# A change to a kernel

A Trainium2 kernel in raw Bass. Each change is traced through the code before it is run; then its result is given, and at the end why.

## The inputs

From the reference program:

~~~python
kernel_name = 'mk_hybrid_d2_jaxref_r8_86de9d'
~~~

The reference program's inputs, by name, type and shape:

~~~text
L0_attn_a_input_tensor: float32 [1, 2048, 128]
L0_attn_a_in_proj_w: float32 [512, 128]
L0_attn_a_conv_w: float32 [256, 4]
L0_attn_a_conv_b: float32 [256]
L0_attn_a_x_proj_w: float32 [40, 256]
L0_attn_a_dt_proj_w: float32 [256, 8]
L0_attn_a_dt_proj_b: float32 [256]
L0_attn_a_A_log: float32 [256, 16]
L0_attn_a_D: float32 [256]
L0_attn_a_out_proj_w: float32 [128, 256]
L0_attn_a_norm_w: float32 [128]
L0_attn_a_ffn_w1: float32 [512, 128]
L0_attn_a_ffn_b1: float32 [512]
L0_attn_a_ffn_w2: float32 [128, 512]
L0_attn_a_ffn_b2: float32 [128]
L0_attn_a_ffn_norm_w: float32 [128]
L0_attn_b_g_ln: float32 [128]
L0_attn_b_Wq: float32 [128, 128]
L0_attn_b_Wkv: float32 [128, 256]
L0_attn_b_Wo: float32 [128, 128]
L0_ffn_Wg: float32 [8, 128]
L0_ffn_W1: float32 [8, 256, 128]
L0_ffn_b1: float32 [8, 256]
L0_ffn_W2: float32 [8, 256, 128]
L0_ffn_b2: float32 [8, 256]
L0_ffn_W3: float32 [8, 128, 256]
L0_ffn_b3: float32 [8, 128]
L1_attn_a_W_in: float32 [128, 512]
L1_attn_a_conv_w: float32 [256, 4]
L1_attn_a_conv_b: float32 [256]
L1_attn_a_W_x: float32 [256, 40]
L1_attn_a_W_dt: float32 [8, 256]
L1_attn_a_b_dt: float32 [256]
L1_attn_a_A_log: float32 [256, 16]
L1_attn_a_D: float32 [256]
L1_attn_a_W_out: float32 [256, 128]
L1_attn_b_w_in: float32 [384, 128]
L1_attn_b_w_out: float32 [128, 128]
L1_ffn_qweights: int32 [6, 128, 128]
L1_ffn_scales: float32 [6, 128, 8]
L1_ffn_biases: float32 [6, 128]
L1_ffn_lora_a: float32 [6, 32, 128]
L1_ffn_lora_b: float32 [6, 128, 32]
L1_ffn_ln_gamma: float32 [3, 128]
L1_ffn_ln_beta: float32 [3, 128]
~~~

## The kernel

This version passes the check below. Parts that the changes do not touch are left out, as marked.

~~~python
from contextlib import ExitStack, contextmanager
import concourse.bass as bass
import numpy as np
from concourse import mybir
F32 = mybir.dt.float32
BF16 = mybir.dt.bfloat16
I32 = mybir.dt.int32
ALU = mybir.AluOpType
ACT = mybir.ActivationFunctionType
AX = mybir.AxisListType
ds = bass.ds
P = 128
TOK = 2048
NT = TOK // P
CH = 512
NC = TOK // CH
TPC = CH // P
D_IN = 256
NH2 = D_IN // P
NS = 16
RANK = 8
XDBL = RANK + 2 * NS
CONV = 4
# ... lines 24 to 29 stand in the diff
EF = 256
NEF = EF // P
HEADS = 16
DH = P // HEADS
PAIRS = SPL * SPL * DH
ALIBI = 12
NEG = -1e30
QL = 6
LORA = 32
SB = P // HEADS
class Memory:
    count = 0
    def __init__(self, nc, ctx, tag):
        self.nc, self.ctx, self.tag = nc, ctx, tag
    def name(self, n):
        Memory.count += 1
        return f"{self.tag}_{n}_{Memory.count}"
    def sb(self, n, shape, dt=F32):
        return self.ctx.enter_context(self.nc.sbuf_tensor(self.name(n), list(shape), dt))
    def ps(self, n, shape, dt=F32):
        return self.ctx.enter_context(self.nc.psum_tensor(self.name(n), list(shape), dt))
    def sem(self, n):
        return self.nc.alloc_semaphore(self.name(n))
@contextmanager
def fresh_semaphores(nc):
    before = nc.snapshot_sems()
    yield
    nc.clear_and_free_semaphores(nc.allocated_since(before))
    nc.all_engine_barrier()
def tile(i):
    return slice(i * P, (i + 1) * P)
def chunk(c):
    return slice(c * CH, (c + 1) * CH)
# ... lines 63 to 75 left out
    for dst, src, sem in loads:
        eng.dma_start(dst[tuple(slice(None) for _ in dst.shape)], src).then_inc(sem, 16)
class LayerNorm:
    def __init__(self, m, g, x, xn, xT=None, turned=None, rounds=1, w=None, first=0, last=NC):
        self.g, self.x, self.xn, self.xT, self.turned, self.rounds, self.w = g, x, xn, xT, turned, rounds, w
        self.first, self.last = first, last
# ... lines 82 to 89 left out
    def at(self, c, r):
# ... lines 91 to 93 left out
    def spread(self, dve, c, r=0):
# ... lines 95 to 97 left out
        if r:
            dve.wait_ge(self.normed, TPC * (self.at(c, r - 1) + 1))
        for j in range(TPC):
            dve.bn_stats(self.bn[:, TPC * c + j, :], src[:, TPC * c + j, :]).then_inc(self.stats_done, 1)
    def moments(self, dve, c, r=0):
        if not self.here(c):
            return
        done = TPC * self.at(c, r)
# ... lines 106 to 114 left out
    def power(self, pool, c, r=0):
        if not self.here(c):
            return
        pool.wait_ge(self.var_ready, self.at(c, r) + 1)
# ... lines 119 to 121 left out
    def normalise(self, dve, c, r=0):
# ... lines 123 to 125 left out
        dve.wait_ge(self.rstd_ready, self.at(c, r) + 1)
        for i in range(TPC * c, TPC * (c + 1)):
            dve.tensor_scalar(self.xn[:, i, :], src[:, i, :], self.mean_var[:, i, 0:1], self.rstd[:, i:i + 1],
                              ALU.subtract, ALU.mult).then_inc(self.normed, 1)
    def turn(self, pe, c):
        if c >= 2:
            pe.wait_ge(self.copied, c - 1)
        for j in range(TPC):
            if self.here(c):
                pe.wait_ge(self.normed, TPC * self.at(c, self.rounds - 1) + j + 1)
            last = pe.transpose(self.turned[:, c % 2, tile(j)], self.xn[:, TPC * c + j, :], self.g["ident"][:, :])
        last.then_inc(self.turned_ready, 1)
    def copy(self, act, c):
        if self.w is not None and c == 0:
            act.wait_ge(self.w.loaded, self.w.full)
        act.wait_ge(self.turned_ready, c + 1)
        act.activation(self.xT[:, chunk(c)], self.turned[:, c % 2, :], ACT.Identity,
                       scale=1.0 if self.w is None else self.w["gain"][:, 0:1]).then_inc(self.copied, 1)
def keep_warm(pe, bank, g, columns, n):
    for _ in range(n):
        pe.matmul(bank, g["ident"][:, :], columns, start=True, stop=True)
def mamba(nc, g, w, tag, x, xn, finish, normed, loads=()):
    with ExitStack() as ctx:
        m = Memory(nc, ctx, tag)
        gate = m.sb("gate", [P, NH2, TOK])
        u = m.sb("u", [P, NH2, TOK])
        with ExitStack() as inner:
            mi = Memory(nc, inner, tag)
            delta = mi.sb("delta", [P, NH2, TOK])
            du = mi.sb("du", [P, NH2, TOK])
            bc3 = mi.sb("bc3", [SPL * 2 * NS, TOK], BF16)
# ... lines 157 to 164 stand in the diff
    with ExitStack() as ctx:
        m = Memory(nc, ctx, tag)
        with ExitStack() as early:
            me = Memory(nc, early, tag + "in")
            xT = me.sb("xT", [P, TOK])
            raw = me.sb("raw", [P, NH2, CONV - 1 + TOK])
            xd = me.sb("xd", [P, TOK])
            rest = me.sb("rest", [XDBL, 2, CH])
            parts = me.sb("parts", [XDBL, SPL, 2, CH], BF16)
        c_rows = [m.sb(f"c_rows{s}", [P, SCT]) for s in range(2)]
        b_rows = [m.sb(f"b_rows{s}", [P, CH]) for s in range(2)]
        part = [m.sb(f"part{s}", [P, CH]) for s in range(2)]
        decay = [m.sb(f"decay{s}", [P, SCT]) for s in range(2)]
        read = [m.sb(f"read{s}", [P, SCT]) for s in range(2)]
# ... lines 179 to 185 stand in the diff
            me = Memory(nc, early, tag + "in")
            acc = me.ps("acc", [P, RING, CH])
            turned = me.ps("turned", [P, 2, CH])
        drive = m.ps("drive", [P, NH2, SCT])
        psy = m.ps("psy", [P, NH2, SCT])
        norm = LayerNorm(m, g, x, xn, xT, turned, first=normed)
        made = m.sem("made")
        raw_copied = m.sem("raw_copied")
        padded = m.sem("padded")
        own_tap = m.sem("own_tap")
        conv = m.sem("conv")
        u_ready = m.sem("u_ready")
        xd_ready = m.sem("xd_ready")
        gate_ready = m.sem("gate_ready")
        delta_ready = m.sem("delta_ready")
        du_ready = m.sem("du_ready")
        a_exp = m.sem("a_exp")
        chain = m.sem("chain")
        split_0 = m.sem("split_0")
        split_1 = m.sem("split_1")
        split_2 = m.sem("split_2")
        rest_ready = m.sem("rest_ready")
        stacked = [m.sem(f"stacked{s}") for s in range(2)]
        c_stored = [m.sem(f"c_stored{k}") for k in range(NSC)]
        b_turned = m.sem("b_turned")
        b_copied = m.sem("b_copied")
        du_turned = m.sem("du_turned")
        du_copied = m.sem("du_copied")
        rows_spread = m.sem("rows_spread")
        c_loaded = [m.sem(f"c_loaded{s}") for s in range(2)]
        b_loaded = [m.sem(f"b_loaded{s}") for s in range(2)]
        decay_ready = m.sem("decay_ready")
        drive_ready = m.sem("drive_ready")
# ... lines 219 to 224 stand in the diff
        read_ready = m.sem("read_ready")
        summed = m.sem("summed")
        gated = m.sem("gated")
# ... lines 228 to 234 stand in the diff
        for s in range(NC + 1):
            items += [("u", s, h) for h in range(NH2) if s < NC]
            items += [("xd", s - 2, 0)] if s >= 2 else []
            items += [("gate", s - 1, h) for h in range(NH2) if s >= 1]
        TAIL = len(items)
        items += [("dt", 0, 0), ("dt", 0, 1), ("xd", NC - 1, 0)]
        items += [("dt", c, h) for c in range(1, NC) for h in range(NH2)]
        bank_of = [k % RING for k in range(TAIL)] + [0, 1, 6, 2, 3, 4, 5, 6, 7]
        reader = {"u": raw_copied, "xd": xd_ready, "dt": delta_ready, "gate": gate_ready}
        def at_bank(b):
            return acc[:, b, :] if b < RING else turned[:, b - RING, :]
        def bank(what, c, h=0):
            return at_bank(bank_of[items.index((what, c, h))])
        def reads(what, c, h):
            return c + 1 if what == "xd" else NH2 * c + h + 1
        def tap(c, k, h):
            return NH2 * ((CONV - 1) * c + k) + h + 1
        def product_made(what, c, h=0):
# ... lines 253 to 258 stand in the diff
            return (NH2 * q + h) % 3
        @block.tensor
        def _(pe):
# ... lines 262 to 277 stand in the diff
                if what == "u" and h == 0:
                    norm.turn(pe, c)
                before = [j for j in range(k) if bank_of[j] == bank_of[k]]
                if before:
                    what0, c0, h0 = items[before[-1]]
                    pe.wait_ge(reader[what0], reads(what0, c0, h0))
                elif k >= TAIL:
                    pe.wait_ge(norm.copied, NC)
                if what == "u" or what == "gate":
                    if h == 0:
                        pe.wait_ge(norm.copied, c + 1)
                    wt = w["in_T"][:, tile((what == "gate") * NH2 + h)]
                    pe.matmul(bank(what, c, h), wt, xT[:, chunk(c)], start=True, stop=True).then_inc(made, 1)
                elif what == "xd":
                    pe.wait_ge(u_ready, NH2 * (c + 1))
                    for half_ in range(NH2):
                        last = pe.matmul(bank("xd", c), w["x_T"][:, half_, :], u[:, half_, chunk(c)],
                                         start=half_ == 0, stop=half_ == NH2 - 1)
                    last.then_inc(made, 1)
                else:
                    pe.wait_ge(xd_ready, c + 1)
                    if (c, h) == (NC - 1, 1):
                        pe.wait_ge(b_copied, 1)
                    pe.matmul(bank("dt", c, h), w["dt_T"][:, tile(h)], xd[:, chunk(c)],
                              start=True, stop=True).then_inc(made, 1)
            def rows(q):
                if q % NS == 0:
                    for s in range(2):
                        pe.wait_ge(stacked[s], 16 * SPL * (q // NS + 1))
# ... lines 307 to 322 stand in the diff
                for h in range(NH2):
                    for b in range(NB):
                        pe.matmul(psy[:, h, chunk(b)], diag_d[:, h, :], u[:, h, time(NS * k, b * CH, (b + 1) * CH)],
                                  start=True, stop=False, skip_group_check=True)
            def sum_states(q):
                for h in range(NH2):
                    pe.wait_ge(read_ready, NH2 * q + h + 1)
                    for b in range(NB):
                        last = pe.matmul(psy[:, h, chunk(b)], g["ident"][:, :], read[h][:, chunk(b)],
                                         start=False, stop=q % NS == NS - 1, skip_group_check=True)
                    last.then_inc(summed, 1)
# ... lines 334 to 351 stand in the diff
            skip(0)
# ... lines 353 to 358 stand in the diff
                    skip(q // NS)
                sum_states(q)
        @block.scalar
        def _(act):
            def softplus(c):
                for h in range(NH2):
                    act.wait_ge(made, product_made("dt", c, h))
                    act.activation(delta[:, h, chunk(c)], bank("dt", c, h), ACT.Softplus,
                                   bias=w["dt_b"][:, h:h + 1]).then_inc(delta_ready, 1)
            act.wait_ge(w.loaded, w.full)
            act.activation(neg_a[:, :, :], w["a_log"][:, :, :], ACT.Exp).then_inc(a_exp, 1)
            for s in range(NC + 2):
                if 2 <= s < NC + 2:
                    c = s - 2
                    for h in range(NH2):
                        act.wait_ge(conv, tap(c, CONV - 2, h))
                        act.activation(u[:, h, chunk(c)], u[:, h, chunk(c)], ACT.Silu).then_inc(u_ready, 1)
                if s < NC:
                    norm.copy(act, s)
                    for h in range(NH2):
                        act.wait_ge(made, product_made("u", s, h))
                        act.activation(raw[:, h, CONV - 1 + s * CH:CONV - 1 + (s + 1) * CH], bank("u", s, h),
                                       ACT.Copy).then_inc(raw_copied, 1)
                if 2 <= s < NC + 1:
                    c = s - 2
                    act.wait_ge(made, product_made("xd", c))
                    act.activation(xd[:, chunk(c)], bank("xd", c), ACT.Copy).then_inc(xd_ready, 1)
                if 1 <= s <= NC:
                    c = s - 1
                    for h in range(NH2):
                        act.wait_ge(made, product_made("gate", c, h))
                        act.activation(gate[:, h, chunk(c)], bank("gate", c, h), ACT.Silu).then_inc(gate_ready, 1)
            for c in range(NC):
                softplus(c)
# ... lines 393 to 399 stand in the diff
            def exps(q, h):
                if NH2 * q + h == 2:
                    for s in range(2):
                        act.wait_ge(stacked[s], STACKED)
                if NH2 * q + h >= 3:
                    act.wait_ge(scanned, NH2 * q + h - 2)
                act.activation(decay[half(q, h)][:, :], delta[:, h, time(q)], ACT.Exp,
                               scale=neg_a[:, h, q % NS:q % NS + 1]).then_inc(decay_ready, 1)
            def carry_over(q, h):
                if q >= 0 and q // NS + 1 < NSC:
                    act.wait_ge(scanned, NH2 * q + h + 1)
                    act.activation(carry[:, h, q % NS:q % NS + 1], state[half(q, h)][:, SCT - 1:SCT], ACT.Copy).then_inc(carried, 1)
            act.wait_ge(delta_ready, NH2 * NC)
            for q in range(STEPS):
                exps(q, 0)
                if q == 0:
                    act.wait_ge(b_copied, 1)
                    diagonals(0)
# ... lines 418 to 426 stand in the diff
        @block.vector
        def _(dve):
            links = [0]
            def link(ins):
                links[0] += 1
                ins.then_inc(chain, 1)
                dve.wait_ge(chain, links[0])
            dve.memset(raw[:, :, 0:CONV - 1], 0.0).then_inc(padded, 1)
            dve.memset(carry[:, :, :], 0.0).then_inc(cleared, 1)
            norm.stats(dve, 0)
            for s in range(NC + 1):
                if s + 1 < NC:
                    norm.stats(dve, s + 1)
                if s < NC:
                    norm.normalise(dve, s)
                if s == 0:
                    dve.wait_ge(padded, 1)
                    dve.wait_ge(w.loaded, w.full)
                    dve.wait_ge(a_exp, 1)
                    link(dve.tensor_scalar(neg_a[:, :, :], neg_a[:, :, :], -1.0, None, ALU.mult))
                    for h in range(NH2):
                        link(dve.tensor_scalar(diag_d[:, h, :], g["ident"][:, :], w["d"][:, h:h + 1], None, ALU.mult))
                if 1 <= s <= NC:
                    c = s - 1
                    for h in range(NH2):
                        dve.wait_ge(raw_copied, NH2 * c + h + 1)
                        dve.tensor_scalar(u[:, h, chunk(c)], raw[:, h, CONV - 1 + c * CH:CONV - 1 + (c + 1) * CH],
                                          w["conv_w"][:, h, CONV - 1:CONV], w["conv_b"][:, h:h + 1],
                                          ALU.mult, ALU.add).then_inc(own_tap, 1)
                    dve.wait_ge(own_tap, NH2 * (c + 1))
                    for k in range(CONV - 1):
                        for h in range(NH2):
                            if k:
                                dve.wait_ge(conv, tap(c, k - 1, h))
                            dve.scalar_tensor_tensor(u[:, h, chunk(c)], raw[:, h, k + c * CH:k + (c + 1) * CH],
                                                     w["conv_w"][:, h, k:k + 1], u[:, h, chunk(c)],
                                                     ALU.mult, ALU.add).then_inc(conv, 1)
            def times_u(c):
                dve.wait_ge(delta_ready, NH2 * (c + 1))
# ... lines 466 to 477 stand in the diff
                        dve.wait_ge(split_2, NC)
                        dve.wait_ge(c_stored[1], 16 * NB)
                    if NH2 * q + h == 2:
                        for s in range(2):
                            dve.wait_ge(stacked[s], STACKED)
                    if NH2 * q + h >= 3:
                        dve.wait_ge(carried, min(NH2 * q + h - 2, NH2 * NS * (NSC - 1)))
# ... lines 485 to 490 stand in the diff
                    if NH2 * q + h >= 3:
                        dve.wait_ge(read_ready, NH2 * q + h - 2)
                    dve.tensor_tensor_scan(state[half(q, h)][:, :], decay[half(q, h)][:, :], drive[:, h, :],
                                           carry[:, h, q % NS:q % NS + 1], ALU.mult, ALU.add).then_inc(scanned, 1)
            def times_gate(k):
                for h in range(NH2):
                    dve.wait_ge(summed, NS * NH2 * (k + 1) - (NH2 - 1 - h))
# ... lines 498 to 515 stand in the diff
                if q % NS == 0:
                    times_gate(q // NS - 1)
            times_gate(NSC - 1)
        @block.gpsimd
        def _(pool):
            def split_rows(c):
                pool.wait_ge(xd_ready, c + 1)
                if c >= 2:
                    pool.wait_ge(stacked[c % 2], 16 * SPL * (c // 2))
                pool.tensor_copy(parts[:, 0, c % 2, :], xd[0:XDBL, chunk(c)]).then_inc(split_0, 1)
                pool.wait_ge(split_0, c + 1)
                pool.tensor_tensor(rest[:, c % 2, :], xd[0:XDBL, chunk(c)], parts[:, 0, c % 2, :], ALU.subtract).then_inc(rest_ready, 1)
                pool.wait_ge(rest_ready, c + 1)
                pool.tensor_copy(parts[:, 1, c % 2, :], rest[:, c % 2, :]).then_inc(split_1, 1)
                pool.wait_ge(split_1, c + 1)
                pool.tensor_tensor(parts[:, 2, c % 2, :], rest[:, c % 2, :], parts[:, 1, c % 2, :],
                                   ALU.subtract).then_inc(split_2, 1)
            def make_part(q):
                pool.wait_ge(b_loaded[q % 2], 16 * (q // 2 + 1))
                if q % NS == 0:
# ... lines 536 to 542 stand in the diff
                if s + 1 < NC:
                    norm.power(pool, s + 1)
                if 2 <= s:
                    split_rows(s - 2)
            make_part(0)
            for k in range(NSC):
                pool.wait_ge(c_stored[k], 16 * NB)
            pool.wait_ge(b_copied, 1)
            for q in range(STEPS):
                if q + 1 < STEPS:
                    make_part(q + 1)
                for h in range(NH2):
                    pool.wait_ge(scanned, NH2 * q + h + 1)
                    if h == 0:
                        pool.wait_ge(c_loaded[q % 2], 16 * (q // 2 + 1))
                    if q:
                        pool.wait_ge(summed, NH2 * (q - 1) + h + 1)
                    pool.tensor_tensor(read[h][:, :], state[half(q, h)][:, :], c_rows[q % 2][:, :], ALU.mult).then_inc(read_ready, 1)
        @block.sync
        def _(sp):
            def row(n, q, first):
                return bc_dram[n:n + 1, time(q, first)].broadcast_to([P, SCT - first])
            def load_rows(q):
                if q % NS == 0:
# ... lines 567 to 573 stand in the diff
            start_loads(sp, loads)
            for c in range(NC):
                if c == NC - 1:
                    sp.wait_ge(made, product_made("gate", NC - 1, 1))
                    sp.wait_ge(conv, tap(NC - 1, CONV - 2, 1))
                    load_rows(0)
                    load_rows(1)
                sp.wait_ge(xd_ready, c + 1)
                sp.dma_start(bc_dram[:, chunk(c)], xd[RANK:XDBL, chunk(c)]).then_inc(c_stored[c // NB], 16)
                sp.wait_ge(split_2, c + 1)
                for s in range(SPL):
                    sp.dma_start(bc3[2 * NS * s:2 * NS * (s + 1), chunk(c)],
                                 parts[RANK:XDBL, s, c % 2, :]).then_inc(stacked[c % 2], 16)
            for q in range(2, STEPS):
                load_rows(q)
def mamba_out_add(nc, g, w, tag, x, xn, gated, raw, eff_all, bias3):
    with ExitStack() as ctx:
        m = Memory(nc, ctx, tag)
        parts = m.sb("parts", [QL // 2, SPL, P], BF16)
        rest = m.sb("rest", [QL // 2, P])
        lora = m.sb("lora", [P, QL, P])
        acc = m.ps("acc", [P, NC, CH])
        psl = m.ps("psl", [P, 2, CH])
        unread = m.ps("unread", [P, CH])
        summed = m.sem("summed")
        added = m.sem("added")
        rest_ready = m.sem("rest_ready")
        scaled = m.sem("scaled")
        lora_copied = m.sem("lora_copied")
# ... lines 603 to 615 left out
        def _(pe):
# ... lines 617 to 621 left out
            for c in range(NC):
                for j in range(TPC):
                    for h in range(NH2):
                        last = pe.matmul(acc[:, c, tile(j)], gated[:, h, tile(TPC * c + j)], w["out_T"][:, h, :],
# ... lines 626 to 629 left out
        def _(dve):
            for c in range(NC):
                dve.wait_ge(summed, c + 1)
                xc = x[:, TPC * c:TPC * (c + 1), :]
                dve.tensor_tensor(xc, acc[:, c, :].rearrange("p (j f) -> p j f", f=P), xc, ALU.add).then_inc(added, 1)
# ... lines 635 to 639 left out
        def _(act):
            act.wait_ge(lora_ready, 1)
            for k in range(2):
                act.activation(lora[:, half * k:half * (k + 1), :], psl[:, k, 0:half * P].rearrange("p (m f) -> p m f", f=P),
                               ACT.Copy).then_inc(lora_copied, 1)
        @block.gpsimd
        def _(pool):
            def scale():
# ... lines 648 to 650 left out
                pool.tensor_scalar(eff_all[:, :, :], eff_all[:, :, :], 1.0 / 7.5, -1.0, ALU.mult, ALU.add).then_inc(scaled, 1)
                pool.wait_ge(scaled, 2)
                pool.tensor_tensor(eff_all[:, :, :], eff_all[:, :, :], raw["scale_T"][:, :, :], ALU.mult).then_inc(scaled, 1)
# ... lines 654 to 672 left out
def mamba_out_ffn(nc, g, w_out, w, tag, x, xn, gated):
    with ExitStack() as ctx:
# ... lines 675 to 702 left out
        def _(pe):
# ... lines 704 to 711 left out
            def turn(c):
                if c:
                    pe.wait_ge(hT_ready, c)
                for j in range(TPC):
                    pe.wait_ge(h_ready, TPC * c + j + 1)
                    last = pe.transpose(pst[:, tile(j)], hm[:, TPC * c + j, :], g["ident"][:, :])
# ... lines 718 to 742 left out
        def _(act):
            def turned(c):
# ... lines 745 to 747 left out
                act.activation(hT[:, :], pst[:, :], ACT.Copy).then_inc(hT_ready, 1)
            act.wait_ge(w.loaded, w.full)
            for c in range(NC):
                if c == 0:
                    turned(0)
# ... lines 753 to 757 left out
                if c + 1 < NC:
                    turned(c + 1)
# ... lines 760 to 767 left out
        def _(dve):
# ... lines 769 to 774 left out
            def rms_of_r():
                link(dve.tensor_tensor(sq[:, :, :], r[:, :, :], r[:, :, :], ALU.mult))
                link(dve.tensor_reduce(ms[:, :], sq[:, :, :], AX.X, ALU.add))
                dve.tensor_scalar(ms[:, :], ms[:, :], 1.0 / P, 1e-12, ALU.mult, ALU.add).then_inc(ms_ready, 1)
                norms[0] += 1
                dve.wait_ge(rms_ready, norms[0])
            def first(c):
# ... lines 782 to 786 left out
                for j in range(TPC):
                    dve.scalar_tensor_tensor(hm[:, TPC * c + j, :], r[:, j, :], rms[:, j:j + 1], w["norm_w"][:, :],
                                             ALU.mult, ALU.mult).then_inc(h_ready, 1)
                dve.wait_ge(h_ready, TPC * (c + 1))
            def second(c):
# ... lines 792 to 796 left out
                for j in range(TPC):
                    link(dve.scalar_tensor_tensor(r[:, j, :], r[:, j, :], rms[:, j:j + 1], w["ffn_norm_w"][:, :],
                                                  ALU.mult, ALU.mult))
# ... lines 800 to 812 left out
def moe(nc, g, w, tag, x, xn, next_rounds):
    with ExitStack() as ctx:
# ... lines 815 to 836 left out
        with ExitStack() as early:
            me = Memory(nc, early, tag + "ln")
            turned = me.ps("turned", [P, 2, CH])
            psl = me.ps("psl", [P, CH])[:, 0:NT * NE].rearrange("p (i e) -> p i e", e=NE)
        norm = LayerNorm(m, g, x, xn, xT, turned, first=NC - 1)
# ... lines 842 to 869 left out
        def _(pe):
            pe.sem_inc(hid_free, SL)
            def tokens(c):
                return chunk(c)
# ... lines 874 to 891 left out
            def turn_weights(c):
                if c >= 2:
                    pe.wait_ge(comb_copied, c - 1)
                for j in range(TPC):
                    last = pe.transpose(psp[:, c % 2, tile(j)], is0[:, TPC * c + j, :], g["ident"][:, :])
                last.then_inc(comb_turned, 1)
            def turn(c):
                pe.wait_ge(o_free, c + 2)
                pe.wait_ge(added, c + 1)
                for j in range(TPC):
                    last = pe.transpose(pst[:, tile(j)], oT[:, tile(j)], g["ident"][:, :])
# ... lines 903 to 941 left out
        def _(act):
# ... lines 943 to 949 left out
            def tail(c, more):
# ... lines 951 to 954 left out
                act.activation(oT[:, :], pso[:, :], ACT.Copy).then_inc(o_free, 1)
# ... lines 956 to 960 left out
            for k in range(K):
# ... lines 962 to 967 left out
                if k in (11, 13):
                    for c in range(k - 11, k - 9):
                        act.wait_ge(comb_turned, c + 1)
                        act.activation(comb_T[:, chunk(c)], psp[:, c % 2, :], ACT.Copy).then_inc(comb_copied, 1)
# ... lines 972 to 975 left out
        def _(dve):
# ... lines 977 to 991 left out
            def find_index(k, marks):
# ... lines 993 to 996 left out
                link(dve.tensor_tensor(marks[:, :, :], marks[:, :, :], last_first, ALU.mult))
# ... lines 998 to 1002 left out
            def softmax():
# ... lines 1004 to 1006 left out
                link(dve.tensor_tensor(weight1[:, :, :], e_gap[:, :, :], weight0[:, :, :], ALU.mult))
            def put_weights():
                link(dve.tensor_tensor(is0[:, :, :], is0[:, :, :], spread(weight0[:, :, :], NE), ALU.mult))
                link(dve.tensor_tensor(is1[:, :, :], is1[:, :, :], spread(weight1[:, :, :], NE), ALU.mult))
                dve.tensor_tensor(is0[:, :, :], is0[:, :, :], is1[:, :, :], ALU.add).then_inc(weights_ready, 1)
            def make_mid(c, k, slot):
# ... lines 1013 to 1015 left out
                dve.scalar_tensor_tensor(mid[:, slot, :], psv[:, f, :], w["b2"][:, e, f:f + 1], silu[:, k % SL, :],
                                         ALU.add, ALU.mult).then_inc(v_free, 1)
            def make_hid(c, k, slot):
# ... lines 1019 to 1023 left out
                dve.tensor_tensor(hid[:, k % SL, :], mid[:, slot, :], w_rows[:, n % WR, :], ALU.mult).then_inc(hid_made, 1)
# ... lines 1025 to 1028 left out
            def tail(c, more):
# ... lines 1030 to 1033 left out
                xc = x_flat[:, chunk(c)]
# ... lines 1035 to 1095 left out
        def _(sp):
            for c in range(NC):
                sp.wait_ge(comb_copied, c + 1)
                sp.dma_start(comb_dram[:, chunk(c)], comb_T[:, chunk(c)]).then_inc(comb_stored[c], 16)
            for c in range(NC):
                sp.wait_ge(comb_stored[c], 16)
                for e in range(NE):
# ... lines 1103 to 1105 left out
                    sp.dma_start(w_rows[:, n % WR, :], comb_dram[e:e + 1, chunk(c)].broadcast_to([P, CH])).then_inc(row_loaded[n % WR], 16)
def qlora_mlp(nc, g, w, tag, x, xn, more):
    with ExitStack() as ctx:
# ... lines 1109 to 1141 left out
        def _(pe):
# ... lines 1143 to 1156 left out
            def turn(n):
                if n >= 2:
                    pe.wait_ge(gelu_done, n - 1)
                for j in range(TPC):
                    pe.wait_ge(normed, TPC * n + j + 1)
                    last = pe.transpose(pst[:, n % 2, tile(j)], yn[:, n % 2, tile(j)], g["ident"][:, :])
# ... lines 1163 to 1179 left out
            for c in range(NC):
# ... lines 1181 to 1183 left out
                for j in range(TPC):
                    last = pe.transpose(psx[:, c % 2, tile(j)], hT[:, tile(TPC * c + j)], g["ident"][:, :])
# ... lines 1186 to 1190 left out
        def _(dve):
            def moments(n):
# ... lines 1193 to 1205 left out
                dve.tensor_scalar(minus_mean[:, n % 2, :], mean_var[:, :, 0], -1.0, None, ALU.mult).then_inc(mean_ready, 1)
                dve.wait_ge(mean_ready, n + 1)
                dve.tensor_scalar(var_eps[:, n % 2, :], mean_var[:, :, 1], 1e-5, None, ALU.add).then_inc(var_ready, 1)
            def residual(n):
# ... lines 1210 to 1213 left out
                dve.scalar_tensor_tensor(hT[:, chunk(c)], psz[:, n % 2, :], w["bias_cols"][:, 2 * b + 1:2 * b + 2],
                                         hT[:, chunk(c)], ALU.add, ALU.add).then_inc(h_ready, 1)
# ... lines 1216 to 1236 left out
        def _(pool):
            norm.power(pool, 0)
            norm.power(pool, 1)
            for n in range(N):
# ... lines 1241 to 1248 left out
                pool.tensor_tensor(shift[:, n % 2, :], minus_mean[:, n % 2, :], rstd[:, n % 2, :],
                                   ALU.mult).then_inc(shift_ready, 1)
# ... lines 1251 to 1275 left out
def attention(nc, g, w, tag, dram, x, xn, alibi):
    with ExitStack() as ctx:
# ... lines 1278 to 1323 left out
        with ExitStack() as early:
            acc = Memory(nc, early, tag + "pr").ps("acc", [P, SPL, CH])
        ps_k = m.ps("ps_k", [P, KB, CH])
        ps_q = m.ps("ps_q", [P, QB, CH])
        with ExitStack() as early:
            turned = Memory(nc, early, tag + "pr").ps("turned", [P, 2, CH])
        ps_o = m.ps("ps_o", [P, 2, CH])
        norm = LayerNorm(m, g, x, xn, xT, turned, rounds=rounds, w=None if alibi else w, first=NC - 1)
# ... lines 1332 to 1374 left out
        q_begins = [min(i for i, (t, kc) in enumerate(q_items) if t // TPC == c) for c in range(NC)]
# ... lines 1376 to 1380 left out
        ends = [max(i for i, item in enumerate(k_items) if item[0] == c) for c in range(NC)]
# ... lines 1382 to 1407 left out
        through = [sum(len(pieces(a)) for a in range(4 * (n // 4 + 1))) for n in range(NK)]
# ... lines 1409 to 1411 left out
        def _(pe):
            def project(c):
                pe.wait_ge(norm.copied, c + 1)
                for o, wt in enumerate((w["wq"], w["wk"])):
                    if c:
                        pe.wait_ge(left[o], c)
                    pe.matmul(acc[:, o, :], wt[:, :], xT[:, chunk(c)], start=True, stop=True).then_inc(projected, 1)
                if c:
                    pe.wait_ge(v_copied, c)
                for j in range(TPC):
                    last = pe.matmul(acc[:, 2, tile(j)], xT[:, tile(TPC * c + j)], w["wv"][:, :], start=True, stop=True)
# ... lines 1423 to 1426 left out
            def part(t, r):
# ... lines 1428 to 1436 left out
            def item(h, n):
# ... lines 1438 to 1447 left out
                for r in range(4):
                    last = pe.matmul(ps_q[32 * r:32 * r + 32, use % QB, 0:width], q_op[h % SLOT][0:NR, part(t, r)],
# ... lines 1450 to 1452 left out
            def scores(b):
# ... lines 1454 to 1460 left out
                for r in range(4):
                    last = pe.matmul(ps_k[32 * r:32 * r + 32, b % KB, 0:width], k_op[h % SLOT][:, part(j, r)],
                                     q_op[h % SLOT][:, c * CH + first:c * CH + first + width], start=True, stop=d < 0,
                                     skip_group_check=True)
                for r in range(4 if d >= 0 else 0):
                    last = pe.matmul(ps_k[32 * r:32 * r + 32, b % KB, 0:P], g["ident_b"][:, part(0, r)],
                                     g["mask_k"][:, :], start=False, stop=True, skip_group_check=True)
                last.then_inc(k_ready, 1)
            def times_v(h, n):
# ... lines 1470 to 1475 left out
                for a, (r, lo, hi) in [(a, piece) for a in range(n, n + 4) for piece in pieces(a)]:
                    j, first = k_items[a][1:3]
                    rows = slice(32 * r, 32 * r + 32)
                    if c == 0 and j:
                        pe.matmul(ps_o[rows, 0, 0:first], zeros[:, :], g["sel"][:, 0:j, :], start=True, stop=True,
                                  skip_group_check=True)
                    pe.matmul(ps_o[rows, c % 2, lo:hi], vh[h % SLOT][:, j, :], probs[:, a % PSLOT, lo - first:hi - first],
# ... lines 1483 to 1545 left out
        def _(act):
            AHEAD = 4
            def second_of_k(c):
                act.wait_ge(left[1], c + 1)
                act.activation(parts[1][:, 1, c, :], rest[1][:, c % 2, :], ACT.Copy).then_inc(second_part[1], 1)
# ... lines 1551 to 1557 left out
            def output(h, c):
# ... lines 1559 to 1563 left out
                act.activation(o_sb[:, c, :], ps_o[:, c % 2, :], ACT.Copy).then_inc(o_read, 1)
            norm.copy(act, 0)
            for c in range(NC):
                for o in range(2):
                    act.wait_ge(projected, 3 * c + o + 1)
                    act.activation(parts[o][:, 0, c, :], acc[:, o, :], ACT.Copy, scale=scale[o]).then_inc(first_part[o], 1)
# ... lines 1570 to 1572 left out
                act.activation(v[:, TPC * c:TPC * (c + 1), :], acc[:, 2, :].rearrange("p (j f) -> p j f", f=P),
                               ACT.Copy).then_inc(v_copied, 1)
# ... lines 1575 to 1584 left out
        def _(dve):
            def use_number(h, c, i):
                return 2 * (NC * (h - FULL) + c) + i
            def remove_first(c):
                for o in range(2):
# ... lines 1590 to 1592 left out
                    dve.scalar_tensor_tensor(rest[o][:, c % 2, :], acc[:, o, :], scale[o], parts[o][:, 0, c, :],
                                             ALU.mult, ALU.subtract).then_inc(left[o], 1)
# ... lines 1595 to 1619 left out
            def add_direct(h, c):
                for i in range(2):
# ... lines 1622 to 1628 left out
                    for j in range(2):
                        xt = x[:, TPC * c + 2 * i + j, :]
                        last = dve.scalar_tensor_tensor(xt, bank[:, j, 0:P], inv_col[:, i, j:j + 1], xt, ALU.mult, ALU.add)
# ... lines 1632 to 1676 left out
        def _(pool):
# ... lines 1678 to 1681 left out
            def split_maxima(h):
                def part(s):
                    return max_parts[:, :, :].rearrange("p r n -> p (r n)")[:, s * NT:(s + 1) * NT]
                pool.wait_ge(neg_ready, h + 1)
                pool.tensor_copy(part(0), neg_max[:, :]).then_inc(chain, 1)
                pool.wait_ge(chain, 3 * h + 1)
                pool.tensor_tensor(part(1), neg_max[:, :], part(0), ALU.subtract).then_inc(chain, 1)
                pool.tensor_tensor(max_rest[:, :], neg_max[:, :], part(0), ALU.subtract).then_inc(chain, 1)
                pool.wait_ge(chain, 3 * h + 3)
                pool.tensor_tensor(part(2), max_rest[:, :], part(1), ALU.subtract).then_inc(max_ready, 1)
            def add_upper(c):
                pool.tensor_tensor(oT[0:ROWS, 2, chunk(c)], oT[0:ROWS, 2, chunk(c)], oT[0:ROWS, 3, chunk(c)], ALU.add).then_inc(upper_ready, 1)
            def add_lower(c):
                pool.tensor_tensor(oT[0:ROWS, 0, chunk(c)], oT[0:ROWS, 0, chunk(c)], oT[0:ROWS, 1, chunk(c)], ALU.add).then_inc(lower_ready, 1)
            def add_both(c):
                pool.wait_ge(upper_ready, c + 1)
                pool.wait_ge(lower_ready, c + 1)
                pool.tensor_tensor(oT[0:ROWS, 0, chunk(c)], oT[0:ROWS, 0, chunk(c)], oT[0:ROWS, 2, chunk(c)], ALU.add).then_inc(total_ready, 1)
            def divide(c):
                pool.wait_ge(total_ready, c + 1)
                pool.wait_ge(share_loaded[c], 16)
                pool.tensor_tensor(oT[0:ROWS, 0, chunk(c)], oT[0:ROWS, 0, chunk(c)], share[:, chunk(c)], ALU.mult).then_inc(divided, 1)
# ... lines 1704 to 1739 left out
        def _(sp):
            def store_parts(c):
                for s, ready in enumerate((first_part, second_part, third_part)):
                    sp.wait_ge(ready[0], c + 1)
                    sp.dma_start(q_dram[:, s, :, chunk(c)], parts[0][:, s, c, :]).then_inc(stored[c], 16)
                for ready in (first_part, second_part, third_part):
                    sp.wait_ge(ready[1], c + 1)
                sp.dma_start(k_dram[:, :, :, chunk(c)].rearrange("h d s t -> (h d) s t"),
# ... lines 1748 to 1765 left out
            def store(h, c):
                sp.wait_ge(o_read, NC * h + c + 1)
                for r in range(4):
                    rows = slice(32 * r, 32 * r + DH + 1)
                    sp.dma_start(o_dram[h, rows, chunk(c)], o_sb[rows, c, :]).then_inc(o_stored[c], 16)
            def load_output(h):
# ... lines 1772 to 1775 left out
                for c in range(NC):
                    sp.dma_start(sums[h * SB:(h + 1) * SB, c, :, :],
                                 rows[DH, :, chunk(c)].rearrange("r (j t) -> j r t", j=SB)).then_inc(o_back, 16)
# ... lines 1779 to 1781 left out
            def load_first(c):
                sp.wait_ge(stored[c], 64)
                load_tokens(0, chunk(c), head0_loaded[c])
# ... lines 1785 to 1808 left out
            for c in range(NC):
                rows = inv_dram[c, :, :, :].rearrange("h j t -> h (j t)").unsqueeze(1)
                sp.dma_start(share[:, chunk(c)], rows.broadcast_to([FULL, DH, CH])).then_inc(share_loaded[c], 16)
# ... lines 1812 to 1818 left out
CONST = ["ident", "minus_half"]
CONST_LATE = ["ident_b", "ones_row", "ones_3", "sel", "iota", "mask_q", "mask_k"]
# ... lines 1821 to 1878 left out
def constants():
    bf = mybir.dt.np(BF16)
    k, q = np.arange(P)[:, None], np.arange(P)[None, :]
    sel = np.zeros((SPL, 2 * NS, NS, P), np.float32)
    for n in range(NS):
        sel[:, n, n] = 1
    slopes = (2.0 ** (-8.0 / HEADS * (np.arange(HEADS, dtype=np.float32) + 1.0))).astype(np.float32)
    pos = np.arange(TOK)
    hi, lo = (pos // P * P).astype(np.float32), (pos % P).astype(np.float32)
    qa, ka = np.zeros((HEADS, ALIBI, TOK), np.float32), np.zeros((HEADS, ALIBI, TOK), np.float32)
    rest = slopes.copy()
    for s in range(SPL):
        part = rest.astype(bf).astype(np.float32)
        rest = rest - part
        for r, p in enumerate((hi, lo)):
            row = 4 * s + 2 * r
            qa[:, row], ka[:, row] = part[:, None], p
            qa[:, row + 1], ka[:, row + 1] = p, -part[:, None]
    return {
# ... lines 1898 to 1901 left out
        "c_sel": sel.reshape(SPL * 2 * NS, NS, P).astype(bf),
# ... lines 1903 to 1910 left out
def layouts(i):
# ... lines 1912 to 1917 left out
    def last_heads(wo):
        a = np.zeros((4, P // 4, 2, P + 2), wo.dtype)
        for i, h in enumerate((HEADS - 2, HEADS - 1)):
# ... lines 1921 to 1974 left out
~~~

## The check

Each version is built for the chip and then run in the instruction-level simulator with its race detector on. The run must end, and the outputs must be finite and agree with the reference within bounds. A version can fail by a data race, a semaphore race, a deadlock, NaN or inf, wrong values, a read of memory that it has not written, or a refusal by the build. The simulator fills memory that was never written with NaN and refuses most reads of bytes that still belong to an earlier tile.

## Change 1, to the kernel above

~~~diff
--- before.py
+++ after.py
@@ -24,6 +24,10 @@
 SPL = 3
 SCT = 1024
 NSC = TOK // SCT
+DIAGONALS = 5
+FIRST = 2
+MADE = DIAGONALS * P
+LATE = SCT - MADE
 FF = 512
 NF = FF // P
 NE = 8
@@ -157,8 +161,8 @@
             bc_dram = nc.dram_tensor(tag + "_bc_rows", (2 * NS, TOK), F32, kind="Internal").ap()
             neg_a = mi.sb("neg_a", [P, NH2, NS])
             diag_d = mi.sb("diag_d", [P, NH2, P])
-            du_T = mi.sb("du_T", [P, NSC, TPC, P])
-            b_cols = mi.sb("b_cols", [P, NSC, TPC, XDBL])
+            du_T = mi.sb("du_T", [P, NSC, DIAGONALS + FIRST, P])
+            b_cols = mi.sb("b_cols", [P, NSC, DIAGONALS, XDBL])
             mamba_state(nc, g, w, tag + "st", x, xn, u, gate, delta, du, du_T, b_cols, bc3, bc_dram, neg_a, diag_d, normed, loads)
         finish(gate)
 def mamba_state(nc, g, w, tag, x, xn, u, gate, delta, du, du_T, b_cols, bc3, bc_dram, neg_a, diag_d, normed, loads):
@@ -179,7 +183,7 @@
         state = [m.sb(f"state{s}", [P, SCT]) for s in range(1, 3)]
         decay.append(m.sb("decay2", [P, SCT]))
         state.insert(0, m.sb("state0", [P, SCT]))
-        diag_b = [m.sb(f"diag_b{s}", [P, TPC, P]) for s in range(2)]
+        diag_b = [m.sb(f"diag_b{s}", [P, DIAGONALS, P]) for s in range(2)]
         carry = m.sb("carry", [P, NH2, NS])
         RING = 6
         with ExitStack() as early:
@@ -219,6 +223,7 @@
         part_ready = m.sem("part_ready")
         diag_ready = m.sem("diag_ready")
         product_ready = m.sem("product_ready")
+        first_made = m.sem("first_made")
         part_placed = m.sem("part_placed")
         scanned = m.sem("scanned")
         carried = m.sem("carried")
@@ -228,7 +233,6 @@
         cleared = m.sem("cleared")
         NB = SCT // CH
         STEPS = NSC * NS
-        MADE = SCT - CH
         STACKED = 16 * SPL * NC // 2
         block = ctx.enter_context(nc.Block())
         items = []
@@ -253,6 +257,7 @@
             return items.index((what, c, h)) + 1
         def early_chunk(k):
             return k * SCT // CH
+        turned_tiles = [(1, j) for j in range(DIAGONALS)] + [(0, j) for j in range(FIRST)]
         def time(q, first=0, last=SCT):
             return slice(q // NS * SCT + first, q // NS * SCT + last)
         def half(q, h):
@@ -262,16 +267,17 @@
             def turn_b():
                 pe.wait_ge(norm.copied, NC)
                 for k in range(NSC):
-                    pe.wait_ge(xd_ready, early_chunk(k) + 1)
-                    for j in range(TPC):
-                        at = (TPC * k + j) * XDBL
+                    pe.wait_ge(xd_ready, early_chunk(k) + 2)
+                    for j in range(DIAGONALS):
+                        at = (DIAGONALS * k + j) * XDBL
                         last = pe.transpose(turned[:, 1, at:at + XDBL], xd[0:XDBL, tile(TPC * early_chunk(k) + j)], g["ident"][0:XDBL, 0:XDBL])
                 last.then_inc(b_turned, 1)
             def turn_du(k):
-                pe.wait_ge(du_ready, early_chunk(k) + 1)
-                pe.wait_ge(delta_ready, NH2 * (k + 1) + 1)
-                for j in range(TPC):
-                    last = pe.transpose(acc[:, 2 * (k + 1), tile(j)], du[:, 1, tile(TPC * early_chunk(k) + j)], g["ident"][:, :])
+                pe.wait_ge(du_ready, early_chunk(k) + 2)
+                pe.wait_ge(delta_ready, NH2 * (k + 1) + 2)
+                for n, (h, j) in enumerate(turned_tiles):
+                    last = pe.transpose(acc[:, 2 * (k + 1) + n // TPC, tile(n % TPC)],
+                                        du[:, h, tile(TPC * early_chunk(k) + j)], g["ident"][:, :])
                 last.then_inc(du_turned, 1)
             def make(k):
                 what, c, h = items[k]
@@ -307,16 +313,22 @@
                 if q:
                     pe.wait_ge(scanned, NH2 * (q - 1) + 1)
                 for b in range(NB):
-                    last = pe.matmul(drive[:, 0, chunk(b)], g["sel"][:, q % NS, :], bc3[:, time(q, b * CH, (b + 1) * CH)],
+                    lo, hi = max(b * CH, FIRST * P), (b + 1) * CH
+                    last = pe.matmul(drive[:, 0, lo:hi], g["sel"][:, q % NS, :], bc3[:, time(q, lo, hi)],
                                      start=True, stop=True)
                 last.then_inc(rows_spread, 1)
-            def products(q):
+            def first_products(q):
                 pe.wait_ge(diag_ready, q + 1)
                 if q % NS == 0:
                     pe.wait_ge(du_copied, q // NS + 1)
+                for j in range(FIRST):
+                    last = pe.matmul(drive[:, 0, tile(j)], du_T[:, q // NS, DIAGONALS + j, :], diag_b[q % 2][:, j, :],
+                                     start=True, stop=True)
+                last.then_inc(first_made, 1)
+            def products(q):
                 if q:
                     pe.wait_ge(scanned, NH2 * q)
-                for j in range(TPC):
+                for j in range(DIAGONALS):
                     last = pe.matmul(drive[:, 1, tile(j)], du_T[:, q // NS, j, :], diag_b[q % 2][:, j, :], start=True, stop=True)
                 last.then_inc(product_ready, 1)
             def skip(k):
@@ -334,18 +346,20 @@
             pe.wait_ge(w.loaded, w.full)
             for k in range(TAIL + 3):
                 make(k)
-            turn_b()
             for k in range(TAIL + 3, TAIL + 7):
                 make(k)
+            turn_b()
             pe.wait_ge(g.late.loaded, g.late.full)
             pe.wait_ge(delta_ready, NH2)
             rows(0)
             for k in range(TAIL + 7, len(items)):
                 make(k)
             turn_du(0)
+            first_products(0)
             products(0)
             turn_du(1)
             rows(1)
+            first_products(1)
             products(1)
             pe.wait_ge(delta_ready, NH2 * NC)
             pe.wait_ge(du_copied, 2)
@@ -353,6 +367,7 @@
             for q in range(STEPS):
                 if q and q + 1 < STEPS:
                     rows(q + 1)
+                    first_products(q + 1)
                     products(q + 1)
                 if q % NS == 0 and q:
                     pe.wait_ge(gated, NH2 * (q // NS))
@@ -393,7 +408,7 @@
             def diagonals(q):
                 if q >= 2:
                     act.wait_ge(product_ready, q - 1)
-                for j in range(TPC):
+                for j in range(DIAGONALS):
                     last = act.activation(diag_b[q % 2][:, j, :], g["ident"][:, :], ACT.Identity,
                                           scale=b_cols[:, q // NS, j, RANK + q % NS:RANK + q % NS + 1])
                 last.then_inc(diag_ready, 1)
@@ -418,9 +433,11 @@
                 exps(q, 1)
                 carry_over(q - 1, 0)
                 act.wait_ge(part_ready, q + 1)
+                if q == 0:
+                    act.wait_ge(du_copied, 1)
                 if q:
                     act.wait_ge(scanned, NH2 * q)
-                act.activation(drive[:, 1, MADE:SCT], part[q % 2][:, :], ACT.Copy).then_inc(part_placed, 1)
+                act.activation(drive[:, 1, MADE:SCT], part[q % 2][:, 0:LATE], ACT.Copy).then_inc(part_placed, 1)
                 carry_over(q - 1, 1)
                 if q + 1 < STEPS:
                     diagonals(q + 1)
@@ -466,12 +483,13 @@
                 dve.tensor_tensor(du[:, :, chunk(c)], delta[:, :, chunk(c)], u[:, :, chunk(c)], ALU.mult).then_inc(du_ready, 1)
             def copy_turned(k):
                 dve.wait_ge(du_turned, k + 1)
-                dve.tensor_copy(du_T[:, k, :, :], acc[:, 2 * (k + 1), :].rearrange("p (j f) -> p j f", f=P)).then_inc(du_copied, 1)
+                both = acc[:, 2 * (k + 1):2 * (k + 1) + 2, :].rearrange("p b (j f) -> p (b j) f", f=P)
+                dve.tensor_copy(du_T[:, k, :, :], both[:, 0:DIAGONALS + FIRST, :]).then_inc(du_copied, 1)
             def make_drive(q):
                 if q % NS == 0:
                     dve.wait_ge(du_ready, NB * (q // NS + 1))
                 dve.wait_ge(rows_spread, q + 1)
-                dve.tensor_tensor(drive[:, 0, :], du[:, 0, time(q)], drive[:, 0, :], ALU.mult).then_inc(drive_ready, 1)
+                dve.tensor_tensor(drive[:, 0, FIRST * P:SCT], du[:, 0, time(q, FIRST * P)], drive[:, 0, FIRST * P:SCT], ALU.mult).then_inc(drive_ready, 1)
             def scans(q):
                 for h in range(NH2):
                     if NH2 * q + h == 1:
@@ -485,6 +503,7 @@
                     dve.wait_ge(decay_ready, NH2 * q + h + 1)
                     if h == 0:
                         dve.wait_ge(drive_ready, q + 1)
+                        dve.wait_ge(first_made, q + 1)
                     else:
                         dve.wait_ge(product_ready, q + 1)
                         dve.wait_ge(part_placed, q + 1)
@@ -498,18 +517,18 @@
                     dve.tensor_tensor(gate[:, h, time(NS * k)], psy[:, h, :], gate[:, h, time(NS * k)], ALU.mult).then_inc(gated, 1)
             dve.wait_ge(made, product_made("xd", NC - 1))
             dve.tensor_copy(xd[:, chunk(NC - 1)], bank("xd", NC - 1)).then_inc(xd_ready, 1)
+            times_u(0)
             dve.wait_ge(b_turned, 1)
-            dve.tensor_copy(b_cols[:, :, :, :], turned[:, 1, 0:NSC * TPC * XDBL].rearrange("p (k j n) -> p k j n", k=NSC, j=TPC)).then_inc(b_copied, 1)
-            times_u(0)
+            dve.tensor_copy(b_cols[:, :, :, :], turned[:, 1, 0:NSC * DIAGONALS * XDBL].rearrange("p (k j n) -> p k j n", k=NSC, j=DIAGONALS)).then_inc(b_copied, 1)
             times_u(1)
             copy_turned(0)
             dve.wait_ge(cleared, 1)
             dve.wait_ge(gate_ready, NH2 * NC)
             make_drive(0)
             times_u(2)
+            times_u(3)
             scans(0)
             copy_turned(1)
-            times_u(3)
             for q in range(1, STEPS):
                 make_drive(q)
                 scans(q)
@@ -536,7 +555,7 @@
                     pool.wait_ge(du_ready, NB * (q // NS + 1))
                 if q >= 2:
                     pool.wait_ge(part_placed, q - 1)
-                pool.tensor_tensor(part[q % 2][:, :], du[:, 1, time(q, MADE)], b_rows[q % 2][:, :],
+                pool.tensor_tensor(part[q % 2][:, 0:LATE], du[:, 1, time(q, MADE)], b_rows[q % 2][:, 0:LATE],
                                    ALU.mult).then_inc(part_ready, 1)
             norm.power(pool, 0)
             for s in range(NC + 2):
@@ -567,7 +586,7 @@
                     sp.wait_ge(c_stored[q // NS], 16 * NB)
                 if q >= 2:
                     sp.wait_ge(part_ready, q - 1)
-                sp.dma_start(b_rows[q % 2][:, :], row(q % NS, q, MADE)).then_inc(b_loaded[q % 2], 16)
+                sp.dma_start(b_rows[q % 2][:, 0:LATE], row(q % NS, q, MADE)).then_inc(b_loaded[q % 2], 16)
                 if q >= 2:
                     sp.wait_ge(read_ready, NH2 * (q - 1))
                 sp.dma_start(c_rows[q % 2][:, :], row(NS + q % NS, q, 0)).then_inc(c_loaded[q % 2], 16)
~~~

### Trace

1. The hunks, in order.
- Constants: DIAGONALS=5, FIRST=2, MADE=640, LATE=384. The old local MADE was 512.
- `du_T` becomes [P,2,7,P] and `b_cols` [P,2,5,40].
- `diag_b` becomes [P,5,P], twice. Semaphore `first_made` is new, the local MADE goes, and `turned_tiles` has seven entries.
- `turn_b`: five tiles per k into `turned[:,1]`. `turn_du`: seven tiles into two `acc` banks.
- `rows`: `drive[:,0,256:1024]`. `first_products`: `drive[:,0,0:256]`. `products`: `drive[:,1,0:640]`.
- PE order: `turn_b` moves after item TAIL+6, and `first_products` follows each `rows`/`turn_du`.
- ACT: five diagonals, a wait on `du_copied`, and a copy to `drive[:,1,640:1024]`.
- DVE: wider `copy_turned`, narrower `make_drive`, a wait on `first_made`, and reordered `times_u`.
- Pool and SP: part and b_rows narrowed to 384 columns.

2. Bank map. `acc` (6 banks) and `turned` (2) are allocated in `early`, then `drive` and `psy` (4 banks each) reuse the space. `drive[:,0]` is banks 0 and 1, `drive[:,1]` is 2 and 3, `psy` is 4 to 7. `acc[:,b]` is bank b, and `turned[:,1]` is bank 7. The aliasing is by hand, so waits must guard it.

3. `turn_b`. Offsets `(DIAGONALS*k+j)*XDBL` run from 0 to 9*40=360 and end at 400, inside 512 columns. k=0 reads xd tiles 0..4, chunks 0 and 1, after xd_ready 2. k=1 reads tiles 8..12, chunks 2 and 3, after xd_ready 4. Is bank 7 free? `pe.wait_ge(norm.copied, NC)` covers the norm's last use, and dt(3,1) waits on `b_copied`. Closed.

4. `turn_du(0)` writes banks 2 and 3 after delta_ready 4, so softplus has read dt(1,0) and dt(1,1). It reads du chunks 0 and 1 after du_ready 2. `turn_du(1)` writes banks 4 and 5 after delta_ready 6, which covers dt(2,0) and dt(2,1), and reads tiles 8..12 after du_ready 4. The merged view `p (b j) f` has j stride 128 and bank stride 512=4*128, so it is regular. It reads tiles 0..6, all written. Closed.

5. Could the new order deadlock? DVE: xd copy, `times_u(0)` (delta_ready 2), b_turned, b_cols copy, `times_u(1)`, `copy_turned(0)`, `make_drive(0)`, `times_u(2)`, `times_u(3)`, `scans(0)`. PE reaches `turn_b` after dt(2,1), which needs nothing later from DVE than xd_ready 3. b_copied then releases dt(3,1), delta_ready reaches 8, and `turn_du(0)` gets du_ready 2. `first_products(0)` needs diag_ready 1 (ACT, after b_copied) and du_copied 1. `turn_du(1)` needs du_ready 4, given before `scans(0)`. `scans(0)` needs first_made 1, product_ready 1 and part_placed 1, all issued before PE waits for scanned. No cycle. At q=1 `rows` waits scanned 1 and `products` scanned 2, both supplied by `scans(0)`.

6. Reuse of operands. `diagonals(q)` waits product_ready q-1, the completion of `products(q-2)`. `first_products(q-2)` precedes it on PE, and the Trainium skill's TensorE page says matmuls complete in program order, so both readers of `diag_b[q%2]` are done. For q=16, du_copied 2 is waited. Closed.

7. SBUF aliasing. Early tiles take 8192+16408+8192+4096+6144 bytes. The overlay puts c_rows at 0..8192, then b_rows, part and decay to 24576, read to 32768, two states to 40960, decay2 to 45056 and state0 to 49152. `diag_b` starts beyond 43032, so its growth covers no early tile. Growth is 3072+320+1024=4416 bytes per partition; the total cannot be formed.

8. Narrow part. `row(q%NS,q,MADE)` broadcasts to SCT-640=384 columns, which is LATE. Pool reads `du[:,1,time(q,640)]`, also 384 wide, after du_ready 2. The ACT copy reads `part[...,0:LATE]`. Columns 0..639 of half 1 come from products and 640..1023 from the copy: complete. For half 0, 0..255 come from `first_products` and 256..1023 from rows times du. Values are complete.

9. Do two engines touch bank 3 together? The old split at 512 put products in bank 2 and the ACT copy in bank 3. `products(q)` now includes j=4, `drive[:,1,512:640]`, the first quarter of bank 3, and ACT writes `drive[:,1,640:1024]`, the rest of bank 3. PE waits: diag_ready q+1, `pe.wait_ge(scanned, NH2*q)`. ACT waits: part_ready q+1, `act.wait_ge(scanned, NH2*q)`. At q=1 both are released by scanned 2. Does ACT wait on product_ready q+1 before its copy? The only product_ready wait is in `diagonals`, with value q-1. `diagonals(q+1)` comes after the copy and waits for product_ready q, one trip behind. PE never waits on part_placed. At q=0, du_copied 1 orders ACT only after DVE's copy, while PE's `products(0)` is released by the same event. Nothing orders the pair on any trip, q=0 to 31.

10. The bytes are disjoint; does that save it? The Trainium skill's PSUM page states that two engines on one bank and quadrant at once raise a collision even at disjoint columns, with colliding ACT writes mostly dropped, and that guards must be by bank and quadrant. Both accesses cover all 128 partitions, so quadrants do not separate them.

11. The same question for bank 0. `rows(q)` increments rows_spread, then `first_products(q)` writes `drive[:,0,0:256]`. DVE's `make_drive(q)` waits only `rows_spread, q+1` and du_ready, then reads and writes `drive[:,0,256:1024]`, whose first 256 columns lie in bank 0. `dve.wait_ge(first_made, q+1)` stands later, in `scans`, and PE has no wait on drive_ready before `first_products`. For q=0, du_copied 1 releases PE while DVE goes on to `make_drive(0)`. This is a second unordered pair on one bank.

12. Weighing. Counts, bounds, byte ownership and liveness close. The riskiest accesses are tile 4 of `products` beside the ACT copy in bank 3, and `first_products` beside `make_drive` in bank 0. Bank 3 is the stronger case, as the same scan count releases both engines. Bank 0 is met earlier, but on many schedules PE may be done first. The expected failure is a PSUM bank conflict; the remaining chance of a pass rests on a detector that compares bytes only.

Verdict before the run: it fails with a data race (chance of passing: 36 in 100).

### Result

The version failed with a data race.

~~~text
PsumBankConflict: PSUM bank conflict (core 0): PE WRITE(m0st_drive_111) and the earlier DVE WRITE(m0st_drive_111) both use PSUM bank 0, partitions 0-31, and nothing orders them: the earlier instruction is DVE instruction #95 and engine PE is only synchronized with DVE instructions through #94.
Prior Instruction I-1545 : DVE TensorTensor wait:S[m0st_rows_spread_144]>=1 out=[dt.float32@m0st_drive_111_set+256:[[2048, 128], [1, 768]]] in=[dt.float32@m0_du_81_set+256:[[4096, 128], [1, 768]], dt.float32@m0st_drive_111_set+256:[[2048, 128], [1, 768]]] op=AluOpType.mult  update:S[m0st_drive_ready_150]++1
Current Instruction I-227 :  PE Matmult wait:S[m0st_du_copied_143]>=1 out=[dt.float32@m0st_drive_111_set:[[2048, 128], [1, 128]]] in=[dt.float32@m0st_diag_b0_106_set:[[640, 128], [1, 128]], dt.float32@m0_du_T_85_set+640:[[1792, 128], [1, 128]]] start_tensor_calc=True stop_tensor_calc=True tile_size=(128, 128) tile_position=(0, 0) 
~~~

## Trying a fix

Step 11 found it: PE I-227, `first_products(0)` in bank 0, is ordered through DVE #94, not `make_drive(0)`, I-1545 (#95). `make_drive` must await `first_made`, which adds no PE wait. Step 9's bank 3 pair needs ACT to await `product_ready` before its copy.

~~~diff
--- before.py
+++ after.py
@@ -434,4 +434,5 @@
                 carry_over(q - 1, 0)
                 act.wait_ge(part_ready, q + 1)
+                act.wait_ge(product_ready, q + 1)
                 if q == 0:
                     act.wait_ge(du_copied, 1)
@@ -490,4 +491,5 @@
                     dve.wait_ge(du_ready, NB * (q // NS + 1))
                 dve.wait_ge(rows_spread, q + 1)
+                dve.wait_ge(first_made, q + 1)
                 dve.tensor_tensor(drive[:, 0, FIRST * P:SCT], du[:, 0, time(q, FIRST * P)], drive[:, 0, FIRST * P:SCT], ALU.mult).then_inc(drive_ready, 1)
             def scans(q):
@@ -504,5 +506,4 @@
                     if h == 0:
                         dve.wait_ge(drive_ready, q + 1)
-                        dve.wait_ge(first_made, q + 1)
                     else:
                         dve.wait_ge(product_ready, q + 1)
~~~

Both PE writes now complete before the other engine enters the bank, and the next trip's PE writes wait for scans that follow those accesses. The new risk is a deadlock: `first_products(q)` and `products(q)` need `diagonals(q)`, which ACT issues before copy q, and `scans(q-1)`, which DVE issues before `make_drive(q)`, so no cycle appears. A hidden fault in an overlay or a left-out line remains possible, but a pass is likely. Chance of passing: 87 in 100.

The patched version passed the check.

The run confirms that the build, the race detector and the values accept the patched version, which was not run on a chip. The patch cures the fault with real order in banks 0 and 3. It gives up the overlap of the ACT copy in bank 3 with tiles 0 to 3 of `products` in bank 2, since `product_ready` covers all five tiles. The ACT hunk was not tested alone, so its need rests on the code.

## Why change 1 failed

The deciding rule, in the Trainium skill's PSUM page, is order by bank and quadrant, not by address. Before the change only `rows` wrote this half on PE, so `rows_spread` put `make_drive` behind every PE write there. The page measures such overlaps on trn2 as `PSUM_COLLISION`, with wrong reads and mostly dropped VectorE writes, so a chip would be harmed whenever the two overlap (not run).

The trace in hindsight. Step 11 decided it, with `du_copied` 1 as PE's release and the late `first_made` wait. Step 12 ranks bank 3 as "the stronger case", yet expects bank 0 to be met earlier, as it was.

Step 5 is false where dt(2,1) "needs nothing later from DVE than xd_ready 3": ACT makes xd_ready 1 to 3, and DVE's copy makes only the fourth. Its finding of no cycle is untouched.

The result settles step 12's doubt: the checker compares banks, not only bytes.

The bank 3 pair of steps 9 and 10 was not reported. The patched version lacks it, as ACT waits for `product_ready` `q + 1` before its copy.

To carry over. When a change puts the split of a PSUM tile between two engines off a bank boundary (here 256 and 640, with banks of 512 fp32), check for every pair of engines that share a bank and a quadrant that a wait stands before the second access itself, not merely before the later reader of both parts.
